# First full version of a four-layer pre-norm GNN kernel in raw Bass: dense adjacency build, SAGE, GCN and mean layers, then an edge-gated layer with batch norm

A Trainium2 kernel in raw Bass, reviewed for correctness before it was run.

## The reference

~~~python
import numpy as np
import jax
import jax.numpy as jnp
def _softmax(x, axis=-1):
    return jax.nn.softmax(x, axis=axis)
def _gelu(x):
    return jax.nn.gelu(x, approximate=True)
def _silu(x):
    return jax.nn.silu(x)
def _sigmoid(x):
    return jax.nn.sigmoid(x)
def _layernorm(x, axis=-1, eps=1e-05):
    m = jnp.mean(x, axis=axis, keepdims=True)
    v = jnp.var(x, axis=axis, keepdims=True)
    return (x - m) / jnp.sqrt(v + eps)
def _scatter_add(tgt, idx, src, axis=0):
    return tgt.at[idx].add(src)
def _segment_sum(src, seg, n):
    return jax.ops.segment_sum(src, seg, n)
kernel_name = 'mk_gnn_preln_d4_gnn_r32_33dd9b'
def setup_inputs(seed: int=0):
    np.random.seed(seed)
    _w = jnp.asarray
    def _rec_inputs():
        import jax
        import jax.numpy as jnp
        _gk = jax.random.key(seed)
        x = -0.000202 + 1 * jax.random.normal(jax.random.fold_in(_gk, 1), (3125, 64), jnp.float32)
        _s = jax.random.randint(jax.random.fold_in(_gk, 2), (50000,), 0, 3125, jnp.int32)
        _d = jax.random.randint(jax.random.fold_in(_gk, 3), (50000,), 0, 3125, jnp.int32)
        _loop = jnp.arange(3125, dtype=jnp.int32)
        src = jnp.concatenate([_s, _d, _loop])
        dst = jnp.concatenate([_d, _s, _loop])
        _o = jnp.argsort(dst, stable=True)
        src = src[_o]
        dst = dst[_o]
        edge_attr_16 = 0.000196303 + 1.00016 * jax.random.normal(jax.random.fold_in(_gk, 11), (103125, 16), jnp.float32)
        edge_attr_32 = 0.000189758 + 1.00013 * jax.random.normal(jax.random.fold_in(_gk, 12), (103125, 32), jnp.float32)
        return (x, src, dst, edge_attr_16, edge_attr_32)
    x, src, dst, edge_attr_16, edge_attr_32 = _rec_inputs()
    def _L0_gnn_setup():
        import jax, jax.numpy as jnp
        import numpy as np
        N_NODES = 3125
        N_EDGES = 50000
        IN_CH = 64
        OUT_CH = 64
        EDGE_DIM = 16
        key = jax.random.key(seed)
        ks = jax.random.split(key, 8)
        x = jax.random.normal(ks[0], (N_NODES, IN_CH), dtype=jnp.float32)
        edge_index = jax.random.randint(ks[1], (2, N_EDGES), 0, N_NODES, dtype=jnp.int64)
        edge_attr = jax.random.normal(ks[2], (N_EDGES, EDGE_DIM), dtype=jnp.float32)
        W_l = jax.random.normal(ks[3], (IN_CH, OUT_CH), dtype=jnp.float32) / np.sqrt(IN_CH)
        b_l = jnp.zeros((OUT_CH,), dtype=jnp.float32)
        W_r = jax.random.normal(ks[4], (IN_CH, OUT_CH), dtype=jnp.float32) / np.sqrt(IN_CH)
        W_e = jax.random.normal(ks[5], (EDGE_DIM, OUT_CH), dtype=jnp.float32) / np.sqrt(EDGE_DIM)
        b_e = jax.random.normal(ks[6], (OUT_CH,), dtype=jnp.float32) * 0.01
        return {'x': x, 'edge_index': edge_index, 'edge_attr': edge_attr, 'W_l': W_l, 'b_l': b_l, 'W_r': W_r, 'W_e': W_e, 'b_e': b_e}
    _L0_gnn_all = _L0_gnn_setup()
    _L0_gnn_in = {k: v for k, v in _L0_gnn_all.items() if k in ('W_l', 'b_l', 'W_r', 'W_e', 'b_e')}
    del _L0_gnn_all
    def _L1_gnn_setup():
        import jax, jax.numpy as jnp
        import numpy as np
        N_NODES = 3125
        N_EDGES = 50000
        IN_CH = 64
        OUT_CH = 64
        key = jax.random.key(seed)
        k_x, k_e, k_w, k_b = jax.random.split(key, 4)
        x = jax.random.normal(k_x, (N_NODES, IN_CH), dtype=jnp.float32)
        edge_index = jax.random.randint(k_e, (2, N_EDGES), 0, N_NODES, dtype=jnp.int64)
        limit = float(np.sqrt(6.0 / (IN_CH + OUT_CH)))
        W = jax.random.uniform(k_w, (IN_CH, OUT_CH), dtype=jnp.float32, minval=-limit, maxval=limit)
        b = jnp.zeros((OUT_CH,), dtype=jnp.float32)
        return {'x': x, 'edge_index': edge_index, 'W': W, 'b': b}
    _L1_gnn_all = _L1_gnn_setup()
    _L1_gnn_in = {k: v for k, v in _L1_gnn_all.items() if k in ('W', 'b')}
    del _L1_gnn_all
    def _L2_gnn_setup():
        import jax, jax.numpy as jnp
        import numpy as np
        N_NODES = 50000
        N_EDGES = 25000
        N_FEAT = 64
        N_LAYERS = 3
        key = jax.random.key(seed)
        k1, k2, k3 = jax.random.split(key, 3)
        x = jax.random.normal(k1, (N_NODES, N_FEAT), dtype=jnp.float32)
        edge_index = jax.random.randint(k2, (2, N_EDGES), 0, N_NODES, dtype=jnp.int64)
        bound = 1.0 / np.sqrt(N_FEAT)
        weights = jax.random.uniform(k3, (N_LAYERS, N_FEAT, N_FEAT), dtype=jnp.float32, minval=-bound, maxval=bound)
        return {'x': x, 'edge_index': edge_index, 'weights': weights}
    _L2_gnn_all = _L2_gnn_setup()
    _L2_gnn_in = {k: v for k, v in _L2_gnn_all.items() if k in ('weights',)}
    del _L2_gnn_all
    def _L3_gnn_setup():
        import jax, jax.numpy as jnp
        import numpy as np
        N_NODES = 3125
        N_EDGES = 50000
        NODE_F = 64
        EDGE_F = 32
        BN_EPS = 1e-05
        key = jax.random.key(seed)
        ks = jax.random.split(key, 8)
        in_dim = 2 * NODE_F + EDGE_F
        scale = 1.0 / np.sqrt(in_dim)
        return {'node_attrs': jax.random.normal(ks[0], (N_NODES, NODE_F), jnp.float32), 'edge_index': jax.random.randint(ks[1], (2, N_EDGES), 0, N_NODES, jnp.int64), 'edge_attrs': jax.random.normal(ks[2], (N_EDGES, EDGE_F), jnp.float32), 'W_f': jax.random.normal(ks[3], (in_dim, NODE_F), jnp.float32) * scale, 'b_f': jnp.zeros((NODE_F,), jnp.float32), 'W_s': jax.random.normal(ks[4], (in_dim, NODE_F), jnp.float32) * scale, 'b_s': jnp.zeros((NODE_F,), jnp.float32), 'gamma': jnp.ones((NODE_F,), jnp.float32), 'beta': jnp.zeros((NODE_F,), jnp.float32)}
    _L3_gnn_all = _L3_gnn_setup()
    _L3_gnn_in = {k: v for k, v in _L3_gnn_all.items() if k in ('W_f', 'b_f', 'W_s', 'b_s', 'gamma', 'beta')}
    del _L3_gnn_all
    return {'x': x, 'src': src, 'dst': dst, 'edge_attr_16': edge_attr_16, 'edge_attr_32': edge_attr_32, 'L0_gnn_W_l': _L0_gnn_in['W_l'], 'L0_gnn_b_l': _L0_gnn_in['b_l'], 'L0_gnn_W_r': _L0_gnn_in['W_r'], 'L0_gnn_W_e': _L0_gnn_in['W_e'], 'L0_gnn_b_e': _L0_gnn_in['b_e'], 'L1_gnn_W': _L1_gnn_in['W'], 'L1_gnn_b': _L1_gnn_in['b'], 'L2_gnn_weights': _L2_gnn_in['weights'], 'L3_gnn_W_f': _L3_gnn_in['W_f'], 'L3_gnn_b_f': _L3_gnn_in['b_f'], 'L3_gnn_W_s': _L3_gnn_in['W_s'], 'L3_gnn_b_s': _L3_gnn_in['b_s'], 'L3_gnn_gamma': _L3_gnn_in['gamma'], 'L3_gnn_beta': _L3_gnn_in['beta']}
def reference(x, src, dst, edge_attr_16, edge_attr_32, L0_gnn_W_l, L0_gnn_b_l, L0_gnn_W_r, L0_gnn_W_e, L0_gnn_b_e, L1_gnn_W, L1_gnn_b, L2_gnn_weights, L3_gnn_W_f, L3_gnn_b_f, L3_gnn_W_s, L3_gnn_b_s, L3_gnn_gamma, L3_gnn_beta):
    import jax
    import jax.numpy as jnp
    def _L0_gnn_ref(x, edge_index, edge_attr, W_l, b_l, W_r, W_e, b_e):
        import jax, jax.numpy as jnp
        import numpy as np
        N_NODES = 3125
        N_EDGES = 50000
        IN_CH = 64
        OUT_CH = 64
        EDGE_DIM = 16
        N = x.shape[0]
        row, col = (edge_index[0], edge_index[1])
        x_j = x[row]
        agg = jax.ops.segment_sum(x_j, col, num_segments=N)
        cnt = jax.ops.segment_sum(jnp.ones((row.shape[0],), x.dtype), col, num_segments=N)
        mean = agg / jnp.maximum(cnt, 1.0)[:, None]
        out = mean @ W_l + b_l + x @ W_r
        e = edge_attr @ W_e + b_e
        out = out + jnp.zeros_like(out).at[col].set(e)
        return out
    def _L1_gnn_ref(x, edge_index, W, b):
        import jax, jax.numpy as jnp
        import numpy as np
        N_NODES = 3125
        N_EDGES = 50000
        IN_CH = 64
        OUT_CH = 64
        N = x.shape[0]
        loop = jnp.arange(N, dtype=edge_index.dtype)
        src = jnp.concatenate([edge_index[0], loop])
        dst = jnp.concatenate([edge_index[1], loop])
        ew = jnp.ones(src.shape[0], dtype=x.dtype)
        deg = jax.ops.segment_sum(ew, dst, num_segments=N)
        dinv = jnp.where(deg > 0, jax.lax.rsqrt(deg), jnp.zeros_like(deg))
        norm = dinv[src] * dinv[dst]
        h = x @ W
        msg = h[src] * norm[:, None]
        out = jax.ops.segment_sum(msg, dst, num_segments=N)
        return out + b
    def _L2_gnn_ref(x, edge_index, weights):
        import jax, jax.numpy as jnp
        import numpy as np
        N_NODES = 50000
        N_EDGES = 25000
        N_FEAT = 64
        N_LAYERS = 3
        n = x.shape[0]
        self_idx = jnp.arange(n, dtype=edge_index.dtype)
        src = jnp.concatenate([edge_index[0], self_idx])
        dst = jnp.concatenate([edge_index[1], self_idx])
        deg = jax.ops.segment_sum(jnp.ones(src.shape[0], dtype=x.dtype), dst, num_segments=n)
        inv_deg = (1.0 / jnp.maximum(deg, 1.0))[:, None]
        for l in range(weights.shape[0]):
            agg = jax.ops.segment_sum(x[src], dst, num_segments=n) * inv_deg
            x = agg @ weights[l].T
        return x
    def _L3_gnn_ref(node_attrs, edge_index, edge_attrs, W_f, b_f, W_s, b_s, gamma, beta):
        import jax, jax.numpy as jnp
        import numpy as np
        N_NODES = 3125
        N_EDGES = 50000
        NODE_F = 64
        EDGE_F = 32
        BN_EPS = 1e-05
        source, target = (edge_index[0], edge_index[1])
        x_i = node_attrs[source]
        x_j = node_attrs[target]
        z = jnp.concatenate([x_i, x_j, edge_attrs], axis=-1)
        h = jax.nn.sigmoid(z @ W_f + b_f) * jax.nn.softplus(z @ W_s + b_s)
        message = jax.ops.segment_sum(h, source, num_segments=node_attrs.shape[0])
        mean = jnp.mean(message, axis=0)
        var = jnp.mean((message - mean) ** 2, axis=0)
        normed = (message - mean) * jax.lax.rsqrt(var + BN_EPS) * gamma + beta
        return node_attrs + normed
    edge_index = jnp.stack([src, dst])
    h = jnp.maximum(_layernorm(x, axis=-1), 0.0)
    x = x + _L0_gnn_ref(h, edge_index, edge_attr_16, L0_gnn_W_l, L0_gnn_b_l, L0_gnn_W_r, L0_gnn_W_e, L0_gnn_b_e)
    h = jnp.maximum(_layernorm(x, axis=-1), 0.0)
    x = x + _L1_gnn_ref(h, edge_index, L1_gnn_W, L1_gnn_b)
    h = jnp.maximum(_layernorm(x, axis=-1), 0.0)
    x = x + _L2_gnn_ref(h, edge_index, L2_gnn_weights)
    h = jnp.maximum(_layernorm(x, axis=-1), 0.0)
    x = x + _L3_gnn_ref(h, edge_index, edge_attr_32, L3_gnn_W_f, L3_gnn_b_f, L3_gnn_W_s, L3_gnn_b_s, L3_gnn_gamma, L3_gnn_beta)
    return x
_drawn_inputs = setup_inputs
def setup_inputs(seed=0):
    import zlib
    import numpy as np
    out = dict(_drawn_inputs(seed))
    spreads = {'L0_gnn_b_l': (0.0, 0.1),
     'L1_gnn_b': (0.0, 0.1),
     'L3_gnn_b_f': (0.0, 0.8),
     'L3_gnn_b_s': (0.0, 0.8),
     'L3_gnn_gamma': (1.0, 0.2),
     'L3_gnn_beta': (0.0, 0.275)}
    factors = {'L0_gnn_b_e': 8.0}
    for name, (base, spread) in spreads.items():
        noise = np.random.default_rng([zlib.crc32(name.encode()), seed]).standard_normal(out[name].shape)
        drawn = base * np.exp(spread * noise) if base else spread * noise
        out[name] = jnp.asarray(drawn.astype(out[name].dtype))
    for name, factor in factors.items():
        out[name] = (out[name] * factor).astype(out[name].dtype)
    return out
~~~

## The kernel

A first version; none has passed the check yet.

The kernel turns the dst-sorted edge list into a dense bf16 count matrix in SBUF, built by one-hot matmuls per destination tile. It runs the SAGE, GCN and three mean-aggregation steps as matmuls against that matrix, with activations split into three bf16 parts to keep fp32 accuracy. The edge-gated layer gathers two projected node tables by indirect DMA, forms sigmoid times softplus on ScalarE and VectorE, and scatters with one-hot matmuls into PSUM. Batch norm and the residual sum close the kernel, with every cross-engine order held by hand-placed semaphores.

~~~python
import concourse.bass as bass
from concourse import mybir
from concourse.bass import ds
from contextlib import ExitStack
N_NODES = 3125
FEAT = 64
N_EDGES = 103125
P = 128
TILES = -(-N_NODES // P)
NPAD = TILES * P
LAST = N_NODES - (TILES - 1) * P
CHUNKS = -(-N_EDGES // (8 * P)) * 8
PAIRS = CHUNKS // 2
PAIRS_PER_ROW = 4
PAIR_ROWS = PAIRS // PAIRS_PER_ROW
QUADS = CHUNKS // 4
EDGE_F = 32
EDGE_D = 16
LAYERS = 5
GROUPS = -(-TILES // 4)
ECAT = EDGE_D + 2
PAD = 4095
ARENA = 18600
def gnn_program(nc, x, src_cols, dst_cols, dst_rows, e16, e32t, sage_wl, sage_bl, sage_wr, sage_we,
                sage_be, gcn_w, gcn_b, mean_wt, wf, bf_, ws, bs_, gamma, beta, out):
    f32, bf16, i32, i16 = mybir.dt.float32, mybir.dt.bfloat16, mybir.dt.int32, mybir.dt.int16
    ALU, ACT, AX = mybir.AluOpType, mybir.ActivationFunctionType, mybir.AxisListType
    table_p = nc.dram_tensor("table_p", [NPAD, 2 * FEAT], f32, kind="Internal").ap()
    table_q = nc.dram_tensor("table_q", [NPAD, 2 * FEAT], f32, kind="Internal").ap()
    with ExitStack() as ctx:
        def sb(name, shape, dt):
            return ctx.enter_context(nc.sbuf_tensor(name, shape, dt))
        def sem(name):
            return ctx.enter_context(nc.semaphore(name))
        adj = sb("adj", [P, TILES * NPAD], bf16)
        arena = sb("arena", [P, ARENA], bf16)
        A3 = adj[:, :].rearrange("p (k d) -> p k d", k=TILES)
        def views(base, wanted, limit):
            found, at = {}, 0
            for name, words, dt in wanted:
                v = base[:, at:at + 2 * words]
                found[name] = v if dt == bf16 else v.bitcast(dt)
                at += 2 * words
            assert at <= limit, at
            return found
        B = views(arena, [("node_iota", NPAD // 2, i16), ("srcf", CHUNKS, f32), ("dstf", CHUNKS, f32),
                          ("oh_src", NPAD, bf16), ("oh_dst", P, bf16), ("later", CHUNKS, f32),
                          ("flag_ids", CHUNKS * 3 // 2, bf16), ("zeros", 256, bf16)], ARENA)
        oh_src = B["oh_src"].rearrange("p (s n) -> p s n", s=2)
        oh_dst = B["oh_dst"].rearrange("p (s n) -> p s n", s=2)
        flag_ids = B["flag_ids"].rearrange("p (c k) -> p c k", k=3)
        S = views(adj, [("src_i", CHUNKS, i32), ("dst_i", CHUNKS, i32), ("drow", 2 * 512, i32),
                        ("ids_i", CHUNKS * 3, i32), ("ids", CHUNKS * 3 // 2, bf16), ("junk", P, bf16),
                        ("pair_dst", PAIRS_PER_ROW * 256, i32)], TILES * NPAD)
        L = views(arena, [("x", TILES * FEAT, f32), ("h", TILES * FEAT, f32), ("t", TILES * FEAT, f32),
                          ("y12", TILES * FEAT, bf16), ("y3", TILES * 33, bf16),
                          ("t12", 1024, f32), ("t3", 1024, f32)], ARENA)
        xs, hs, ts = (L[k].rearrange("p (t f) -> p t f", f=FEAT) for k in ("x", "h", "t"))
        y12 = L["y12"].rearrange("p (t f) -> p t f", f=2 * FEAT)
        y3 = L["y3"].rearrange("p (t f) -> p t f", f=66)
        t12 = L["t12"].rearrange("p (s n) -> p s n", s=2)
        t3 = L["t3"].rearrange("p (s n) -> p s n", s=2)
        SLOTS = 8
        M = views(adj, [("node_iota", NPAD // 2, i16), ("srcf", CHUNKS, f32), ("src_i", CHUNKS, i32),
                        ("dst_i", CHUNKS, i32), ("oh", SLOTS * NPAD // 2, bf16), ("e_t", 2 * 512, f32),
                        ("gp", 2 * 512, f32), ("gq", 2 * 512, f32), ("z", 2 * 512, f32),
                        ("en", 2 * 256, f32), ("ab", 2 * 256, f32), ("ln", 2 * 256, f32),
                        ("hm", 2 * 256, f32), ("m1", 256, bf16), ("m2", 256, bf16), ("m3", 256, bf16),
                        ("msg", TILES * FEAT, f32), ("pq", 2 * 256, f32), ("zeros", 256, bf16),
                        ("now", 16, i32)], TILES * NPAD)
        ident = sb("ident", [P, P], f32)
        ident16 = sb("ident16", [P, P], bf16)
        after = sb("after", [P, P], f32)
        ones = sb("ones", [P, P], f32)
        last_id = sb("last_id", [P, TILES], f32)
        cnt = sb("cnt", [P, TILES], f32)
        scale = sb("scale", [P, 3, TILES], f32)
        stat = sb("stat", [P, 3, TILES], f32)
        gat_i = sb("gat_i", [P, TILES], i32)
        w12 = sb("w12", [P, LAYERS, 65], f32)
        w3 = sb("w3", [65, LAYERS, 65], f32)
        wroot = sb("wroot", [FEAT, FEAT], f32)
        wlast = sb("wlast", [ECAT, FEAT], f32)
        wpq = sb("wpq", [FEAT, 4 * FEAT], f32)
        bpq = sb("bpq", [1, 4 * FEAT], f32)
        ecat = sb("ecat", [P, TILES, ECAT], f32)
        wedge = sb("wedge", [EDGE_F, 2 * FEAT], f32)
        vecs = sb("vecs", [P, 3, FEAT], f32)
        bounds = sb("bounds", [P, 2 * PAIRS_PER_ROW], f32)
        tgrid = sb("tgrid", [P, 2, TILES], f32)
        pnum = sb("pnum", [P, 2, PAIRS_PER_ROW], f32)
        hit = sb("hit", [P, PAIRS_PER_ROW, 2, TILES], f32)
        ext = sb("ext", [2 * TILES, 1], f32)
        row = sb("row", [1, 5, TILES], f32)
        trip = sb("trip", [1, 3, TILES], i32)
        tmp_i = sb("tmp_i", [P, P], i32)
        bn = sb("bn", [P, 3, FEAT], f32)
        eps = sb("eps", [P, 1], f32)
        ps = ctx.enter_context(nc.psum_tensor("ps", [P, 8 * 512], f32))
        def bank(b, n=512):
            return ps[:, 512 * b:512 * b + n]
        adj_acc = ps[:, 0:NPAD]
        last_acc = ps[:, 7 * 512:7 * 512 + 1]
        s_const = sem("s_const"); s_const_v = sem("s_const_v"); s_w = sem("s_w"); s_in = sem("s_in")
        s_wz = sem("s_wz")
        s_ch = sem("s_ch")
        s_drow = [sem(f"s_drow{b}") for b in range(2)]; s_drow_free = sem("s_drow_free")
        s_pair = sem("s_pair"); s_hit = sem("s_hit"); s_hitT = sem("s_hitT"); s_ext = sem("s_ext")
        s_extT = sem("s_extT"); s_trip = sem("s_trip"); s_ready = sem("s_ready")
        s_oh = sem("s_oh"); s_chunk = sem("s_chunk"); s_tile = sem("s_tile"); s_merge = sem("s_merge"); s_lastz = sem("s_lastz")
        s_adj_v = sem("s_adj_v"); s_adj_a = sem("s_adj_a")
        s_x = sem("s_x"); s_gat = sem("s_gat"); s_e16 = sem("s_e16")
        s_var = sem("s_var"); s_std = sem("s_std"); s_y = sem("s_y"); s_agg = sem("s_agg")
        s_t12 = sem("s_t12"); s_t3 = sem("s_t3"); s_proj = sem("s_proj"); s_used = sem("s_used")
        s_cat = sem("s_cat"); s_catT = sem("s_catT"); s_catS = sem("s_catS"); s_catO = sem("s_catO")
        s_catU = sem("s_catU")
        s_pq = [sem(f"s_pq{b}") for b in range(2)]; s_io3 = sem("s_io3"); s_idx3 = sem("s_idx3"); s_in3 = sem("s_in3")
        s_et = [sem(f"s_et{b}") for b in range(2)]; s_g = [sem(f"s_g{b}") for b in range(2)]
        s_z = sem("s_z"); s_add1 = sem("s_add1"); s_add = sem("s_add"); s_en = sem("s_en"); s_ab = sem("s_ab")
        s_e2 = sem("s_e2"); s_ln = sem("s_ln"); s_one = sem("s_one"); s_rcp = sem("s_rcp"); s_mx = sem("s_mx")
        s_hm = sem("s_hm"); s_m1 = sem("s_m1"); s_r1 = sem("s_r1"); s_m2 = sem("s_m2"); s_m3 = sem("s_m3")
        s_oh3 = sem("s_oh3"); s_sc = sem("s_sc"); s_now = sem("s_now"); s_go = sem("s_go"); s_z3 = sem("s_z3");
        s_msg = sem("s_msg"); s_sum = sem("s_sum"); s_sq = sem("s_sq"); s_sqs = sem("s_sqs")
        s_bnv = sem("s_bnv"); s_bns = sem("s_bns"); s_fin = sem("s_fin"); s_out = sem("s_out")
        block = ctx.enter_context(nc.Block())
        def tile_trip(eng, t):
            first = eng.value_load(trip[0:1, 0, ds(t, 1)], min_val=0, max_val=PAIRS - 1)
            count = eng.value_load(trip[0:1, 1, ds(t, 1)], min_val=1, max_val=PAIRS)
            before = eng.value_load(trip[0:1, 2, ds(t, 1)], min_val=0, max_val=PAIRS * TILES)
            return first, count, before
        def chunk_of(first, j, a):
            c = nc.s_assert_within((first + j) * 2 + a, 0, CHUNKS - 1,
                                   skip_runtime_bounds_check_because="a tile's pairs end at its last pair")
            return ds(c, 1)
        n_weights = 0
        @block.sync
        def _(sp):
            nonlocal n_weights
            sp.dma_start(S["dst_i"], dst_cols).then_inc(s_in, 16)
            sp.dma_start(S["src_i"], src_cols).then_inc(s_in, 16)
            sp.dma_start(S["pair_dst"][0:PAIR_ROWS, :],
                         dst_rows.rearrange("(r q) e -> r (q e)", r=PAIR_ROWS)).then_inc(s_pair, 16)
            dflat = dst_rows.rearrange("c e -> (c e)")
            with sp.Fori(0, QUADS // 2) as i:
                for b in range(2):
                    sp.wait_ge(s_drow_free, 2 * i + b + 1)
                    sp.dma_start(S["drow"][:, 512 * b:512 * (b + 1)],
                                 dflat[ds(i * 1024 + 512 * b, 512)].partition_broadcast(P)).then_inc(s_drow[b], 16)
            sp.wait_ge(s_wz, 1)
            w_list = [sage_wl, gcn_w] + [mean_wt[64 * l:64 * (l + 1), :] for l in range(3)]
            moves = []
            for l, w in enumerate(w_list):
                moves += [(w12[0:64, l, 0:64], w), (w12[64:128, l, 0:64], w), (w3[0:64, l, 0:64], w)]
            moves += [(wroot[:, :], sage_wr), (wlast[0:16, :], sage_we), (wlast[16:17, :], sage_be),
                      (wlast[17:18, :], sage_bl)]
            for k, (w, b_row) in enumerate(((wf, bf_), (ws, bs_))):
                moves += [(wpq[0:64, 64 * k:64 * (k + 1)], w[0:64, :]),
                          (wpq[0:64, 128 + 64 * k:128 + 64 * (k + 1)], w[64:128, :]),
                          (bpq[:, 128 + 64 * k:128 + 64 * (k + 1)], b_row),
                          (wedge[:, 64 * k:64 * (k + 1)], w[128:160, :])]
            for k, v in enumerate((gcn_b, gamma, beta)):
                moves.append((vecs[:, k, :], v.rearrange("o f -> (o f)").partition_broadcast(P)))
            for to, of in moves:
                sp.dma_start(to, of).then_inc(s_w, 16)
            n_weights = len(moves)
            sp.wait_ge(s_adj_v, TILES + 1)
            sp.wait_ge(s_adj_a, TILES + 1)
            sp.dma_start(xs, x.rearrange("(t p) f -> p t f", p=P)).then_inc(s_x, 16)
            for t in range(TILES):
                sp.wait_ge(s_catU, GROUPS + t + 1)
                b = t % 2
                v = M["pq"][:, 256 * b:256 * (b + 1)]
                sp.dma_start(table_p[P * t:P * (t + 1), :], v[:, 0:128]).then_inc(s_pq[b], 16)
                sp.dma_start(table_q[P * t:P * (t + 1), :], v[:, 128:256]).then_inc(s_pq[b], 16)
            sp.dma_start(M["src_i"], src_cols).then_inc(s_in3, 16)
            sp.dma_start(M["dst_i"], dst_cols).then_inc(s_in3, 16)
            with sp.Fori(0, QUADS // 2) as i:
                for b in range(2):
                    sp.wait_ge(s_z, 2 * i + b + 1)
                    sp.dma_start(M["e_t"][0:EDGE_F, 512 * b:512 * (b + 1)],
                                 e32t[:, ds(i * 1024 + 512 * b, 512)]).then_inc(s_et[b], 16)
            sp.wait_ge(s_fin, 1)
            full = (TILES - 1) * P
            sp.dma_start(out[0:full, :].rearrange("(t p) f -> p t f", p=P), xs[:, 0:TILES - 1, :]).then_inc(s_out, 16)
            sp.dma_start(out[full:N_NODES, :], xs[0:LAST, TILES - 1, :]).then_inc(s_out, 16)
            sp.wait_ge(s_out, 32)
        @block.gpsimd
        def _(pool):
            g = nc.gpsimd
            g.iota(B["node_iota"], pattern=[[1, NPAD]], base=0, channel_multiplier=0)
            idv = S["ids_i"].rearrange("p (c k) -> p c k", k=3)
            g.iota(idv[:, :, 0], pattern=[[512, QUADS], [0, 4]], base=0, channel_multiplier=0)
            g.iota(idv[:, :, 1], pattern=[[0, QUADS], [128, 4]], base=0, channel_multiplier=0)
            g.iota(idv[:, :, 2], pattern=[[0, CHUNKS]], base=1, channel_multiplier=1)
            g.iota(tmp_i[:], pattern=[[1, P]], base=0, channel_multiplier=-1).then_inc(s_const, 1)
            pool.wait_ge(s_const_v, 1)
            g.iota(tmp_i[:, 0:25], pattern=[[P, TILES]], base=0, channel_multiplier=0)
            g.iota(tmp_i[:, 25:50], pattern=[[P, TILES]], base=P, channel_multiplier=0)
            g.iota(tmp_i[:, 50:54], pattern=[[1, 4]], base=1, channel_multiplier=4)
            g.iota(tmp_i[:, 54:58], pattern=[[-1, 4]], base=PAIRS, channel_multiplier=-4).then_inc(s_const, 1)
            pool.wait_ge(s_gat, 1)
            for t in range(TILES):
                g.indirect_dma_start(out=ecat[:, t, 0:EDGE_D], out_offset=None, in_=e16,
                                     in_offset=bass.IndirectOffsetOnAxis(ap=gat_i[:, t:t + 1], axis=0)
                                     ).then_inc(s_e16, 16)
            pool.wait_ge(s_used, LAYERS * GROUPS + 2)
            g.iota(M["node_iota"], pattern=[[1, NPAD]], base=0, channel_multiplier=0).then_inc(s_io3, 1)
            pool.wait_ge(s_idx3, 1)
            for b in range(2):
                pool.wait_ge(s_pq[b], 32 * ((TILES + 1 - b) // 2))
            with pool.Fori(0, QUADS // 2) as i:
                for b in range(2):
                    pool.wait_ge(s_add, 2 * i + b + 1)
                    now = M["now"][:, 8 * b:8 * b + 8]
                    g.tensor_copy(now[:, 0:4], M["src_i"][:, ds(i * 8 + 4 * b, 4)])
                    g.tensor_copy(now[:, 4:8], M["dst_i"][:, ds(i * 8 + 4 * b, 4)]).then_inc(s_now, 1)
                    pool.wait_ge(s_now, 2 * i + b + 1)
                    pool.sem_inc(s_go, 1)
                    for c in range(4):
                        o = 512 * b + 128 * c
                        g.indirect_dma_start(out=M["gp"][:, o:o + 128], out_offset=None, in_=table_p,
                                             in_offset=bass.IndirectOffsetOnAxis(ap=now[:, c:c + 1], axis=0)
                                             ).then_inc(s_g[b], 16)
                        g.indirect_dma_start(out=M["gq"][:, o:o + 128], out_offset=None, in_=table_q,
                                             in_offset=bass.IndirectOffsetOnAxis(ap=now[:, 4 + c:5 + c], axis=0)
                                             ).then_inc(s_g[b], 16)
        @block.vector
        def _(v):
            dve = nc.vector
            chain = [0]
            def link(ins):
                chain[0] += 1
                ins.then_inc(s_ch, 1)
                v.wait_ge(s_ch, chain[0])
            dve.memset(w12[:], 0.0)
            dve.memset(bpq[:], 0.0)
            link(dve.memset(w3[:], 0.0))
            dve.memset(w3[64:65, :, 64:65], 1.0).then_inc(s_wz, 1)
            dve.memset(ones[:], 1.0)
            dve.memset(eps[:], 1e-5)
            dve.memset(last_id[:], 0.0)
            dve.memset(B["zeros"], 0.0)
            v.wait_ge(s_const, 1)
            dve.tensor_scalar(ident[:], tmp_i[:], 0.0, None, ALU.is_equal)
            dve.tensor_scalar(ident16[:], tmp_i[:], 0.0, None, ALU.is_equal)
            dve.tensor_copy(S["ids"], S["ids_i"])
            dve.tensor_scalar(after[:], tmp_i[:], 0.0, None, ALU.is_gt).then_inc(s_const_v, 1)
            v.wait_ge(s_in, 32)
            dve.tensor_copy(B["srcf"], S["src_i"])
            link(dve.tensor_copy(B["dstf"], S["dst_i"]))
            v.wait_ge(s_const, 2)
            dve.tensor_copy(tgrid[:, :, :], tmp_i[:, 0:50].rearrange("p (a t) -> p a t", a=2))
            dve.tensor_copy(pnum[:, :, :], tmp_i[:, 50:58].rearrange("p (a t) -> p a t", a=2))
            v.wait_ge(s_pair, 16)
            pd = S["pair_dst"][0:PAIR_ROWS, :].rearrange("p (q e) -> p q e", q=PAIRS_PER_ROW)
            dve.tensor_reduce(bounds[0:PAIR_ROWS, 0:4], pd, AX.X, ALU.min)
            link(dve.tensor_reduce(bounds[0:PAIR_ROWS, 4:8], pd, AX.X, ALU.max))
            r = slice(0, PAIR_ROWS)
            for q in range(PAIRS_PER_ROW):
                link(dve.tensor_scalar(hit[r, q, 0, :], tgrid[r, 0, :], bounds[r, 4 + q:5 + q], None, ALU.is_le))
                link(dve.scalar_tensor_tensor(hit[r, q, 0, :], tgrid[r, 1, :], bounds[r, q:q + 1], hit[r, q, 0, :],
                                              ALU.is_gt, ALU.mult))
                dve.tensor_scalar(hit[r, q, 1, :], hit[r, q, 0, :], pnum[r, 0, q:q + 1], None, ALU.mult).then_inc(s_ch, 1)
                chain[0] += 1
                v.wait_ge(s_ch, chain[0])
                link(dve.tensor_scalar(hit[r, q, 0, :], hit[r, q, 0, :], pnum[r, 1, q:q + 1], None, ALU.mult))
            dve.memset(row[:, 4, :], 0.0).then_inc(s_hit, 1)
            v.wait_ge(s_hitT, 1)
            dve.tensor_reduce(ext[:, :], ps[0:2 * TILES, 0:PAIR_ROWS * 4], AX.X, ALU.max).then_inc(s_ext, 1)
            v.wait_ge(s_extT, 1)
            er = ps[0:1, 512:512 + 2 * TILES]
            link(dve.tensor_scalar(row[:, 0, :], er[:, 0:TILES], -1.0, float(PAIRS), ALU.mult, ALU.add))
            link(dve.tensor_scalar(row[:, 0, :], row[:, 0, :], float(PAIRS - 1), None, ALU.min))
            link(dve.tensor_tensor(row[:, 1, :], er[:, TILES:2 * TILES], row[:, 0, :], ALU.subtract))
            link(dve.tensor_scalar(row[:, 1, :], row[:, 1, :], 1.0, None, ALU.max))
            link(dve.tensor_tensor_scan(row[:, 2, :], row[:, 1, :], row[:, 4, :], 0.0, ALU.add, ALU.add))
            link(dve.tensor_tensor(row[:, 3, :], row[:, 2, :], row[:, 1, :], ALU.subtract))
            dve.tensor_copy(trip[:, 0:2, :], row[:, 0:2, :])
            link(dve.tensor_copy(trip[:, 2, :], row[:, 3, :]))
            v.sem_inc(s_drow_free, 2)
            with v.Fori(0, QUADS // 2) as i:
                for b in range(2):
                    v.wait_ge(s_drow[b], i * 16 + 16)
                    for c in range(4):
                        col = ds(i * 8 + (4 * b + c), 1)
                        ins = dve.scalar_tensor_tensor(
                            S["junk"][:, 128 * (c % 2):128 * (c % 2) + 128],
                            S["drow"][:, 512 * b + 128 * c:512 * b + 128 * c + 128], B["dstf"][:, col], after[:],
                            ALU.is_equal, ALU.mult, accum_out=B["later"][:, col])
                        ins.then_inc(s_merge, 1)
                        v.wait_ge(s_merge, i * 8 + (4 * b + c + 1))
                    v.sem_inc(s_drow_free, 1)
            m0 = CHUNKS
            link(dve.tensor_scalar(B["later"], B["later"], 0.0, None, ALU.is_equal))
            link(dve.tensor_tensor(flag_ids, S["ids"].rearrange("p (c k) -> p c k", k=3),
                                   B["later"].unsqueeze(2).broadcast_to([P, CHUNKS, 3]), ALU.mult))
            dve.memset(last_acc, 0.0).then_inc(s_lastz, 1)
            v.wait_ge(s_lastz, 1)
            v.sem_inc(s_adj_v, 1)
            v.sem_inc(s_ready, 1)
            def merge(t, wait_for):
                v.wait_ge(s_merge, wait_for)
                dve.tensor_tensor(last_id[:, ds(t, 1)], last_id[:, ds(t, 1)], last_acc,
                                  ALU.max).then_inc(s_merge, 1)
            with v.Fori(0, TILES) as t:
                first, count, before = tile_trip(v, t)
                with v.Fori(0, count) as j:
                    for a in range(2):
                        v.wait_ge(s_chunk, (before + j) * 2 + (a + 1))
                        merge(t, (before + j) * 2 + t * 2 + (m0 + a))
                        col = chunk_of(first, j, a)
                        dve.tensor_scalar(oh_src[:, a, :], B["node_iota"], B["srcf"][:, col], None, ALU.is_equal)
                        dve.tensor_scalar(oh_dst[:, a, :], B["node_iota"][:, ds(t * P, P)], B["dstf"][:, col],
                                          None, ALU.is_equal).then_inc(s_oh, 1)
                for a in range(2):
                    v.wait_ge(s_chunk, (before + count) * 2 + (a + 1))
                    merge(t, (before + count) * 2 + t * 2 + (m0 + a))
                v.wait_ge(s_merge, (before + count) * 2 + t * 2 + (m0 + 2))
                dve.memset(last_acc, 0.0).then_inc(s_lastz, 1)
                v.wait_ge(s_lastz, t + 2)
                v.wait_ge(s_tile, t + 1)
                dve.tensor_copy(A3[:, 16:TILES, ds(t * P, P)],
                                ps[:, 2048:NPAD].rearrange("p (k d) -> p k d", d=P)).then_inc(s_adj_v, 1)
            v.wait_ge(s_adj_v, TILES + 1)
            v.wait_ge(s_adj_a, TILES + 1)
            v.wait_ge(s_w, 16 * n_weights)
            link(dve.tensor_scalar(stat[:, 0, :], last_id[:], -1.0, 0.0, ALU.add, ALU.max))
            dve.tensor_copy(gat_i[:], stat[:, 0, :]).then_inc(s_gat, 1)
            link(dve.tensor_scalar(stat[:, 1, :], last_id[:], 0.0, None, ALU.is_gt))
            dve.memset(ecat[:, :, EDGE_D + 1:ECAT], 1.0)
            link(dve.tensor_copy(ecat[:, :, EDGE_D], stat[:, 1, :]))
            v.wait_ge(s_x, 16)
            wide = [P, TILES, FEAT]
            def over(s):
                return s.unsqueeze(2).broadcast_to(wide)
            n_std = [0]
            def layernorm_relu():
                link(dve.tensor_reduce(stat[:, 0, :], xs, AX.X, ALU.add))
                link(dve.tensor_scalar(stat[:, 0, :], stat[:, 0, :], -1.0 / FEAT, None, ALU.mult))
                link(dve.tensor_tensor(hs, xs, over(stat[:, 0, :]), ALU.add))
                link(dve.tensor_tensor(ts, hs, hs, ALU.mult))
                link(dve.tensor_reduce(stat[:, 1, :], ts, AX.X, ALU.add))
                dve.tensor_scalar(stat[:, 1, :], stat[:, 1, :], 1.0 / FEAT, 1e-5, ALU.mult, ALU.add).then_inc(s_var, 1)
                n_std[0] += 1
                v.wait_ge(s_std, n_std[0])
                link(dve.reciprocal(stat[:, 2, :], stat[:, 2, :]))
                link(dve.tensor_tensor(hs, hs, over(stat[:, 2, :]), ALU.mult))
                link(dve.tensor_scalar(hs, hs, 0.0, None, ALU.max))
            def split_y(y, l):
                link(dve.tensor_copy(y12[:, :, 0:FEAT], y))
                link(dve.tensor_tensor(ts, y, y12[:, :, 0:FEAT], ALU.subtract))
                link(dve.tensor_copy(y12[:, :, FEAT:2 * FEAT], ts))
                dve.tensor_tensor(y3[:, :, 0:FEAT], ts, y12[:, :, FEAT:2 * FEAT], ALU.subtract).then_inc(s_y, 1)
            link(dve.memset(y3[:, :, FEAT:FEAT + 2], 1.0))
            ps3 = [bank(2), bank(3)]
            po = [bank(4), bank(5)]
            for l in range(LAYERS):
                if l in (0, 1, 2):
                    layernorm_relu()
                if l == 0:
                    split_y(hs, l)
                elif l == 1:
                    link(dve.tensor_tensor(ts, hs, over(scale[:, 1, :]), ALU.mult))
                    split_y(ts, l)
                elif l == 2:
                    split_y(hs, l)
                else:
                    split_y(ts, l)
                for g in range(GROUPS):
                    b, n = g % 2, min(4, TILES - 4 * g)
                    G = GROUPS * l + g
                    v.wait_ge(s_agg, G + 1)
                    if G >= 2:
                        v.wait_ge(s_proj, G - 1)
                    dve.tensor_copy(t3[0:65, b, 0:P * n], ps3[b][0:65, 0:P * n]).then_inc(s_t3, 1)
                    v.wait_ge(s_proj, G + 1)
                    o = po[b].rearrange("p (t w) -> p t w", w=P)
                    tt = slice(4 * g, 4 * g + n)
                    sc = scale[:, min(l, 2), tt]
                    if l == 0:
                        link(dve.tensor_copy(cnt[:, tt], o[:, 0:n, 64]))
                        link(dve.tensor_scalar(scale[:, 0, tt], cnt[:, tt], 1.0, None, ALU.max))
                        link(dve.reciprocal(scale[:, 0, tt], scale[:, 0, tt]))
                    dve.tensor_tensor(ts[:, tt, :], o[:, 0:n, 0:FEAT], sc.unsqueeze(2).broadcast_to([P, n, FEAT]),
                                      ALU.mult).then_inc(s_used, 1)
                v.wait_ge(s_used, GROUPS * (l + 1) + 2)
                if l == 0:
                    v.wait_ge(s_e16, 16 * TILES)
                    dve.tensor_tensor(ecat[:, :, 0:EDGE_D], ecat[:, :, 0:EDGE_D],
                                      ecat[:, :, EDGE_D:EDGE_D + 1].broadcast_to([P, TILES, EDGE_D]),
                                      ALU.mult).then_inc(s_cat, 1)
                    d24 = adj[:, 0:(TILES - 1) * (NPAD + P)].rearrange("p (k d) -> p k d", k=TILES - 1)[:, :, 0:P]
                    link(dve.tensor_tensor(d24, d24, ident16[:, :].unsqueeze(1).broadcast_to([P, TILES - 1, P]), ALU.add))
                    dl = A3[:, TILES - 1, NPAD - P:NPAD]
                    link(dve.tensor_tensor(dl, dl, ident16[:, :], ALU.add))
                    link(dve.tensor_scalar(scale[:, 2, :], cnt[:, :], 1.0, None, ALU.add))
                    link(dve.reciprocal(scale[:, 2, :], scale[:, 2, :]))
                    dve.tensor_copy(stat[:, 1, :], scale[:, 2, :]).then_inc(s_var, 1)
                    n_std[0] += 1
                    v.wait_ge(s_std, n_std[0])
                    link(dve.tensor_copy(scale[:, 1, :], stat[:, 2, :]))
                    link(dve.tensor_tensor(xs, xs, ts, ALU.add))
                    for g in range(GROUPS):
                        n = min(4, TILES - 4 * g)
                        v.wait_ge(s_catO, g + 1)
                        dve.tensor_tensor(xs[:, 4 * g:4 * g + n, :], xs[:, 4 * g:4 * g + n, :],
                                          bank(0, FEAT * n).rearrange("p (t f) -> p t f", f=FEAT),
                                          ALU.add).then_inc(s_catU, 1)
                    v.wait_ge(s_catU, GROUPS)
                elif l == 1:
                    link(dve.tensor_tensor(xs, xs, ts, ALU.add))
                    link(dve.tensor_tensor(xs, xs, vecs[:, 0:1, :].broadcast_to(wide), ALU.add))
                elif l == 4:
                    link(dve.tensor_tensor(xs, xs, ts, ALU.add))
            layernorm_relu()
            v.sem_inc(s_cat, 1)
            for t in range(TILES):
                b = t % 2
                v.wait_ge(s_catO, GROUPS + t + 1)
                if t >= 2:
                    v.wait_ge(s_pq[b], 32 * (t // 2))
                dve.tensor_copy(M["pq"][:, 256 * b:256 * (b + 1)], bank(b, 256)).then_inc(s_catU, 1)
            v.wait_ge(s_in3, 32)
            v.wait_ge(s_io3, 1)
            link(dve.tensor_copy(M["srcf"], M["src_i"]))
            link(dve.memset(M["zeros"], 0.0))
            link(dve.tensor_scalar(M["dst_i"], M["dst_i"], float(N_NODES - 1), None, ALU.min))
            dve.tensor_scalar(M["src_i"], M["src_i"], float(N_NODES - 1), None, ALU.min).then_inc(s_idx3, 1)
            v.sem_inc(s_add, 2)
            v.wait_ge(s_idx3, 1)
            with v.Fori(0, QUADS // 2) as i:
                for b in range(2):
                    q = i * 2 + b
                    def half(name, lo=0, n=256):
                        return M[name][:, n * b + lo:n * b + lo + n]
                    def one_hot(c):
                        slot = 4 * b + c
                        v.wait_ge(s_sc, i * 8 + (4 * b + c + 1))
                        dve.tensor_scalar(M["oh"][:, slot * NPAD:(slot + 1) * NPAD], M["node_iota"],
                                          M["srcf"][:, ds(i * 8 + 4 * b + c, 1)], None,
                                          ALU.is_equal).then_inc(s_oh3, 1)
                    zb = M["z"][:, 512 * b:512 * (b + 1)]
                    v.wait_ge(s_z, q + 3)
                    v.wait_ge(s_g[b], i * 128 + 128)
                    dve.tensor_tensor(zb, M["gp"][:, 512 * b:512 * (b + 1)], bank(4 + b), ALU.add).then_inc(s_add1, 1)
                    v.wait_ge(s_add1, q + 1)
                    dve.tensor_tensor(zb, zb, M["gq"][:, 512 * b:512 * (b + 1)], ALU.add).then_inc(s_add, 1)
                    one_hot(0)
                    one_hot(1)
                    z3 = zb.rearrange("p (c w) -> p c w", w=P)
                    en, ab, ln, hm = (half(k).rearrange("p (c w) -> p c w", w=FEAT) for k in ("en", "ab", "ln", "hm"))
                    v.wait_ge(s_en, q + 1)
                    dve.tensor_scalar(en, en, 1.0, None, ALU.add).then_inc(s_one, 1)
                    v.wait_ge(s_ln, q + 1)
                    dve.scalar_tensor_tensor(ln, z3[:, :, FEAT:P], 0.0, ln, ALU.max, ALU.add).then_inc(s_mx, 1)
                    v.wait_ge(s_one, q + 1)
                    dve.reciprocal(en, en).then_inc(s_rcp, 1)
                    v.wait_ge(s_mx, q + 1)
                    v.wait_ge(s_rcp, q + 1)
                    dve.tensor_tensor(hm, en, ln, ALU.mult).then_inc(s_hm, 1)
                    one_hot(2)
                    m1 = M["m1"][:, 256 * b:256 * (b + 1)]
                    m2 = M["m2"][:, 256 * b:256 * (b + 1)]
                    m3 = M["m3"][:, 256 * b:256 * (b + 1)]
                    v.wait_ge(s_m1, q + 1)
                    dve.tensor_tensor(half("hm"), half("hm"), m1, ALU.subtract).then_inc(s_r1, 1)
                    one_hot(3)
                    v.wait_ge(s_m2, q + 1)
                    dve.tensor_tensor(m3, half("hm"), m2, ALU.subtract).then_inc(s_m3, 1)
            v.wait_ge(s_tile, TILES + 1)
            msg = M["msg"].rearrange("p (t f) -> p t f", f=FEAT)
            dve.tensor_copy(M["msg"], ps[:, 0:TILES * FEAT]).then_inc(s_msg, 1)
            v.wait_ge(s_sum, 1)
            link(dve.tensor_scalar(bn[:, 0, :], bank(6, FEAT), -1.0 / N_NODES, None, ALU.mult))
            link(dve.tensor_tensor(msg, msg, bn[:, 0:1, :].broadcast_to(wide), ALU.add))
            dve.tensor_tensor(ts, msg, msg, ALU.mult).then_inc(s_sq, 1)
            v.wait_ge(s_sqs, 1)
            dve.tensor_scalar(bn[:, 1, :], bank(7, FEAT), 1.0 / N_NODES, 1e-5, ALU.mult, ALU.add).then_inc(s_bnv, 1)
            v.wait_ge(s_bns, 1)
            link(dve.reciprocal(bn[:, 2, :], bn[:, 2, :]))
            link(dve.tensor_tensor(bn[:, 2, :], bn[:, 2, :], vecs[:, 1, :], ALU.mult))
            link(dve.tensor_tensor(msg, msg, bn[:, 2:3, :].broadcast_to(wide), ALU.mult))
            link(dve.tensor_tensor(msg, msg, vecs[:, 2:3, :].broadcast_to(wide), ALU.add))
            dve.tensor_tensor(xs, xs, msg, ALU.add).then_inc(s_fin, 1)
        @block.scalar
        def _(act):
            a = nc.scalar
            a.preload_act_table(ACT.Sqrt)
            act.wait_ge(s_ready, 1)
            act.sem_inc(s_adj_a, 1)
            with act.Fori(0, TILES) as t:
                act.wait_ge(s_tile, t + 1)
                a.copy(A3[:, 0:16, ds(t * P, P)],
                       ps[:, 0:2048].rearrange("p (k d) -> p k d", d=P)).then_inc(s_adj_a, 1)
            n_var = [0]
            def root():
                n_var[0] += 1
                act.wait_ge(s_var, n_var[0])
                a.activation(stat[:, 2, :], stat[:, 1, :], ACT.Sqrt).then_inc(s_std, 1)
            def cat_group(at, with_last):
                g = at % GROUPS
                b, n = g % 2, min(4, TILES - 4 * g)
                act.wait_ge(s_catT, at + 1)
                if with_last:
                    a.copy(t3[0:ECAT, b, 0:P * n], bank(7)[0:ECAT, 0:P * n])
                a.copy(t12[0:FEAT, b, 0:P * n], bank(6)[0:FEAT, 0:P * n]).then_inc(s_catS, 1)
            for l in range(LAYERS):
                if l < 3:
                    root()
                for g in range(GROUPS):
                    b, n = g % 2, min(4, TILES - 4 * g)
                    G = GROUPS * l + g
                    act.wait_ge(s_agg, G + 1)
                    if G >= 2:
                        act.wait_ge(s_proj, G - 1)
                    a.copy(t12[:, b, 0:P * n], bank(b, P * n)).then_inc(s_t12, 1)
                if l == 0:
                    root()
                    for g in range(GROUPS):
                        cat_group(g, True)
            root()
            for g in range(GROUPS):
                cat_group(GROUPS + g, False)
            a.preload_act_table_set("natural_log_exp_and_others")
            with act.Fori(0, QUADS // 2) as i:
                for b in range(2):
                    q = i * 2 + b
                    def half(name):
                        return M[name][:, 256 * b:256 * (b + 1)].rearrange("p (c w) -> p c w", w=FEAT)
                    z3 = M["z"][:, 512 * b:512 * (b + 1)].rearrange("p (c w) -> p c w", w=P)
                    act.wait_ge(s_add, q + 3)
                    a.activation(half("en"), z3[:, :, 0:FEAT], ACT.Exp, scale=-1.0).then_inc(s_en, 1)
                    a.activation(half("ab"), z3[:, :, FEAT:P], ACT.Abs).then_inc(s_ab, 1)
                    act.wait_ge(s_ab, q + 1)
                    a.activation(half("ab"), half("ab"), ACT.Exp, scale=-1.0).then_inc(s_e2, 1)
                    act.wait_ge(s_e2, q + 1)
                    a.activation(half("ln"), half("ab"), ACT.Ln, bias=1.0).then_inc(s_ln, 1)
                    act.wait_ge(s_hm, q + 1)
                    act.wait_ge(s_sc, q * 4 + 4)
                    a.copy(M["m1"][:, 256 * b:256 * (b + 1)], M["hm"][:, 256 * b:256 * (b + 1)]).then_inc(s_m1, 1)
                    act.wait_ge(s_r1, q + 1)
                    a.copy(M["m2"][:, 256 * b:256 * (b + 1)], M["hm"][:, 256 * b:256 * (b + 1)]).then_inc(s_m2, 1)
            act.wait_ge(s_bnv, 1)
            a.activation(bn[:, 2, :], bn[:, 1, :], ACT.Sqrt).then_inc(s_bns, 1)
        @block.tensor
        def _(pe):
            mm = nc.tensor.matmul
            pe.wait_ge(s_hit, 1)
            r = slice(0, PAIR_ROWS)
            for q in range(PAIRS_PER_ROW):
                last = mm(ps[0:2 * TILES, q * PAIR_ROWS:(q + 1) * PAIR_ROWS],
                          hit[r, q, :, :].rearrange("p a t -> p (a t)"), ident[r, 0:PAIR_ROWS], start=True, stop=True)
            last.then_inc(s_hitT, 1)
            pe.wait_ge(s_ext, 1)
            mm(ps[0:1, 512:512 + 2 * TILES], ext[:, :], ident[0:2 * TILES, 0:2 * TILES], start=True,
               stop=True).then_inc(s_extT, 1)
            pe.wait_ge(s_ready, 1)
            pe.wait_ge(s_const_v, 1)
            pe.sem_inc(s_chunk, 2)
            zl = B["zeros"][:, 0:P]
            zr = B["zeros"][:, 0:512]
            with pe.Fori(0, TILES) as t:
                first, count, before = tile_trip(pe, t)
                pe.wait_ge(s_adj_a, t + 1)
                pe.wait_ge(s_adj_v, t + 1)
                for k in range(7):
                    n = min(512, NPAD - 512 * k)
                    mm(bank(k, n), zl, zr[:, 0:n], start=True, stop=False)
                with pe.Fori(0, count) as j:
                    for a in range(2):
                        pe.wait_ge(s_oh, (before + j) * 2 + (a + 1))
                        for k in range(TILES):
                            mm(adj_acc[:, P * k:P * (k + 1)], oh_src[:, a, P * k:P * (k + 1)], oh_dst[:, a, :],
                               start=False, stop=False)
                        pe.wait_ge(s_merge, (before + j) * 2 + t * 2 + (CHUNKS + a + 2))
                        for k in range(3):
                            last = mm(last_acc, oh_dst[:, a, :],
                                      flag_ids[:, chunk_of(first, j, a), k], start=(k == 0), stop=(k == 2))
                        last.then_inc(s_chunk, 1)
                for k in range(7):
                    last = mm(ps[:, 512 * k:512 * k + 1], zl, zr[:, 0:1], start=False, stop=True)
                last.then_inc(s_tile, 1)
            def aggregate(l, g):
                b, n = g % 2, min(4, TILES - 4 * g) * P
                G = GROUPS * l + g
                if G >= 2:
                    pe.wait_ge(s_t12, G - 1)
                    pe.wait_ge(s_t3, G - 1)
                for k in range(TILES):
                    mm(bank(b, n), y12[:, k, :], A3[:, k, 512 * g:512 * g + n], start=(k == 0), stop=(k == TILES - 1))
                for k in range(TILES):
                    last = mm(bank(2 + b)[0:65, 0:n], y3[:, k, 0:65], A3[:, k, 512 * g:512 * g + n],
                              start=(k == 0), stop=(k == TILES - 1))
                last.then_inc(s_agg, 1)
            def project(l, g):
                b = g % 2
                G = GROUPS * l + g
                pe.wait_ge(s_t12, G + 1)
                pe.wait_ge(s_t3, G + 1)
                pe.wait_ge(s_used, G + 1)
                for i in range(min(4, TILES - 4 * g)):
                    o = ps[:, 512 * (4 + b) + P * i:512 * (4 + b) + P * i + 65]
                    mm(o, t12[:, b, P * i:P * (i + 1)], w12[:, l, :], start=True, stop=False)
                    last = mm(o, t3[0:65, b, P * i:P * (i + 1)], w3[:, l, :], start=False, stop=True)
                last.then_inc(s_proj, 1)
            def cat_group(at, with_last):
                g = at % GROUPS
                n = min(4, TILES - 4 * g)
                for i in range(n):
                    last = nc.tensor.transpose(bank(6)[0:FEAT, P * i:P * (i + 1)], hs[:, 4 * g + i, :], ident[:, :])
                    if with_last:
                        last = nc.tensor.transpose(bank(7)[0:ECAT, P * i:P * (i + 1)], ecat[:, 4 * g + i, :], ident[:, :])
                last.then_inc(s_catT, 1)
                pe.wait_ge(s_catS, at + 1)
            pe.wait_ge(s_w, 16 * n_weights)
            pe.sem_inc(s_used, 2)
            for l in range(LAYERS):
                pe.wait_ge(s_y, l + 1)
                if l == 1:
                    pe.wait_ge(s_catU, GROUPS)
                for g in range(GROUPS):
                    aggregate(l, g)
                    if g:
                        project(l, g - 1)
                project(l, GROUPS - 1)
                if l == 0:
                    pe.wait_ge(s_cat, 1)
                    for g in range(GROUPS):
                        b, n = g % 2, min(4, TILES - 4 * g)
                        cat_group(g, True)
                        if g:
                            pe.wait_ge(s_catU, g)
                        for i in range(n):
                            o = bank(0)[:, FEAT * i:FEAT * (i + 1)]
                            mm(o, t12[0:FEAT, b, P * i:P * (i + 1)], wroot[:, :], start=True, stop=False)
                            last = mm(o, t3[0:ECAT, b, P * i:P * (i + 1)], wlast[:, :], start=False, stop=True)
                        last.then_inc(s_catO, 1)
            pe.wait_ge(s_cat, 2)
            for g in range(GROUPS):
                b, n = g % 2, min(4, TILES - 4 * g)
                cat_group(GROUPS + g, False)
                for i in range(n):
                    t = 4 * g + i
                    if t >= 2:
                        pe.wait_ge(s_catU, GROUPS + t - 1)
                    o = bank(t % 2, 4 * FEAT)
                    mm(o, t12[0:FEAT, b, P * i:P * (i + 1)], wpq[:, :], start=True, stop=False)
                    mm(o, ones[0:1, :], bpq[:, :], start=False, stop=True).then_inc(s_catO, 1)
            pe.wait_ge(s_catU, GROUPS + TILES)
            pe.wait_ge(s_idx3, 1)
            for k in range(4):
                mm(bank(k), M["zeros"][:, 0:P], M["zeros"][:, 0:512], start=True, stop=False)
            pe.sem_inc(s_z, 2)
            pe.sem_inc(s_sc, SLOTS)
            def attributes(q, b, trips):
                pe.wait_ge(s_et[b], trips * 16 + 16)
                pe.wait_ge(s_add, q + 1)
                for c in range(4):
                    last = mm(ps[:, 512 * (4 + b) + P * c:512 * (4 + b) + P * (c + 1)],
                              M["e_t"][0:EDGE_F, 512 * b + P * c:512 * b + P * (c + 1)], wedge[:, :],
                              start=True, stop=True)
                last.then_inc(s_z, 1)
            def scatter(q, b):
                pe.wait_ge(s_m3, q + 1)
                for c in range(4):
                    pe.wait_ge(s_oh3, q * 4 + (c + 1))
                    row0 = (4 * b + c) * NPAD
                    for k in range(TILES):
                        for part in ("m1", "m2", "m3"):
                            last = mm(ps[:, FEAT * k:FEAT * (k + 1)], M["oh"][:, row0 + P * k:row0 + P * (k + 1)],
                                      M[part][:, 256 * b + FEAT * c:256 * b + FEAT * (c + 1)], start=False, stop=False)
                    last.then_inc(s_sc, 1)
            attributes(0, 0, 0)
            with pe.Fori(0, QUADS // 2 - 1) as i:
                attributes(i * 2 + 1, 1, i)
                scatter(i * 2, 0)
                attributes(i * 2 + 2, 0, i + 1)
                scatter(i * 2 + 1, 1)
            attributes(QUADS - 1, 1, QUADS // 2 - 1)
            scatter(QUADS - 2, 0)
            scatter(QUADS - 1, 1)
            for k in range(4):
                last = mm(ps[:, 512 * k:512 * k + 1], M["zeros"][:, 0:P], M["zeros"][:, 0:1], start=False, stop=True)
            last.then_inc(s_tile, 1)
            msg = M["msg"].rearrange("p (t f) -> p t f", f=FEAT)
            pe.wait_ge(s_msg, 1)
            for t in range(TILES):
                last = mm(bank(6, FEAT), ones[:, :], msg[:, t, :], start=(t == 0), stop=(t == TILES - 1))
            last.then_inc(s_sum, 1)
            pe.wait_ge(s_sq, 1)
            for t in range(TILES):
                rows = P if t < TILES - 1 else LAST
                last = mm(bank(7, FEAT), ones[0:rows, :], ts[0:rows, t, :], start=(t == 0), stop=(t == TILES - 1))
            last.then_inc(s_sqs, 1)
def kernel(x, src, dst, edge_attr_16, edge_attr_32, L0_gnn_W_l, L0_gnn_b_l, L0_gnn_W_r, L0_gnn_W_e, L0_gnn_b_e,
           L1_gnn_W, L1_gnn_b, L2_gnn_weights, L3_gnn_W_f, L3_gnn_b_f, L3_gnn_W_s, L3_gnn_b_s, L3_gnn_gamma,
           L3_gnn_beta):
    import numpy as np
    import concourse.bacc as bacc
    from concourse.bass_utils import run_bass_kernel_spmd
    def padded(a, size, value):
        a = np.asarray(a)
        wide = np.full((size,) + a.shape[1:], value, a.dtype)
        wide[:a.shape[0]] = a
        return wide
    src_rows = padded(src, CHUNKS * P, PAD).reshape(CHUNKS, P)
    dst_rows = padded(dst, CHUNKS * P, PAD).reshape(CHUNKS, P)
    row = lambda a: np.asarray(a).reshape(1, FEAT)
    w2 = np.asarray(L2_gnn_weights)
    arrays = {
        "x": padded(x, NPAD, 0),
        "src_cols": src_rows.T, "dst_cols": dst_rows.T, "dst_rows": dst_rows,
        "e16": edge_attr_16, "e32t": padded(edge_attr_32, CHUNKS * P, 0).T,
        "sage_wl": L0_gnn_W_l, "sage_bl": row(L0_gnn_b_l), "sage_wr": L0_gnn_W_r, "sage_we": L0_gnn_W_e,
        "sage_be": row(L0_gnn_b_e), "gcn_w": L1_gnn_W, "gcn_b": row(L1_gnn_b),
        "mean_wt": w2.transpose(0, 2, 1).reshape(3 * FEAT, FEAT),
        "wf": L3_gnn_W_f, "bf": row(L3_gnn_b_f), "ws": L3_gnn_W_s, "bs": row(L3_gnn_b_s),
        "gamma": row(L3_gnn_gamma), "beta": row(L3_gnn_beta),
    }
    arrays = {f"in_{k}": np.ascontiguousarray(a) for k, a in arrays.items()}
    nc = bacc.Bacc("TRN2", target_bir_lowering=False, num_devices=1)
    args = [nc.dram_tensor(k, a.shape, mybir.dt.from_np(a.dtype), kind="ExternalInput").ap()
            for k, a in arrays.items()]
    args.append(nc.dram_tensor("out_x", (N_NODES, FEAT), mybir.dt.float32, kind="ExternalOutput").ap())
    gnn_program(nc, *args)
    result = run_bass_kernel_spmd(nc, [arrays], core_ids=[0])
    return result.results[0]["out_x"]
~~~

## The check

The check is the build for the chip, then a run in the instruction-level simulator with its race detector on. The run must end, and the outputs must be finite and agree with the reference within bounds. The ways it can end:

A. it passes
B. a data race: two accesses to the same memory (SBUF, PSUM or DRAM) that nothing orders, a PSUM bank conflict among them
C. a semaphore race: a wait that different increments can meet, or an increment or clear that is not ordered with a wait and can change what the wait sees
D. deadlock or hang: instructions wait on each other for ever, whether the build finds the cycle, the simulator stops, or the run times out
E. NaN or inf turns up in an output or on the way
F. wrong values: finite, but they differ from the reference by more than the check allows
G. a read of memory that was never written or still holds another tile's data, or an access out of bounds
H. the build refuses the kernel: no space, an operand or instruction that the hardware rules do not allow, or a check of the builder such as low-precision accumulation
I. the chip stops the program with an error

## The review, before the run

Constants: TILES 25, NPAD 3200, CHUNKS 808, PAIRS 404, PAIR_ROWS 101, QUADS 202, GROUPS 7, LAST 53.

**Space.** `adj` takes 160000 B, `arena` 37200 B and the small tensors about 14 KB, roughly 211.3 KB per partition. The Trainium skill's SBUF page gives about 208 KiB (212992 B) usable, so it fits narrowly. The views end at 17640 (B) and 18546 (L), both under 18600.

**Adjacency loop.**
- `s_merge` starts at 808 and each tile adds 2·count+2, so the wait `(before + j) * 2 + t * 2 + (m0 + a)` equals the value left by the previous merge.
- At chunk n, PE waits for n+2t+810. That is the vector slot n+1 merge, which needs only chunk n-1, so `last_acc` is never overwritten early and there is no cycle.
- One-hot slot reuse waits until chunk n-2 is done.
- VectorE copies banks 4–6, ScalarE banks 0–3, and bank 7 holds `last_acc`. PE re-zeroes only after both `s_adj_*` reach t+1.

**Tile ranges.** Pair 402 has a maximum of 4095 from padding but hits only tile 24. Pair 403 hits nothing. First, count and prefix are exact small integers.

**Aliasing.** S is last read before `s_ready`. B is last read before `s_tile` 25, and `xs` loads after both `s_adj` waits. M is written only after `s_used` reaches 37 or later.

**Dense layers.**
- GROUPS is odd, so G=6 and G=7 both use b=0, and the G-2 waits alone would not cover that.
- `project(l, GROUPS - 1)` waits for both copies, and `s_y` follows vector's `s_used` wait, so the boundary is ordered.
- The five `s_var`/`s_std` exchanges match ScalarE's five `root()` calls before the edge loop.
- Mean scale, `cnt + 1`, the diagonal add, the transposed weights and the GCN bias agree with the reference.

**Edge loop.**
- `s_z` and `s_add` start at 2 and `s_sc` at 8. Waits q+3, q+1 and 4q+4 give two-deep z, e_t and gather buffers and eight one-hot slots.
- `s_g[b]` gains 8·16=128 per trip and is waited in full.
- PE runs scatter(q-2) before attributes(q), so vector's `one_hot` waits are always met.
- `hm`, `m1`, `m2` and `m3` reuse is covered by `s_m2`, `s_sc` and `s_hm`.
- Padded ids are clamped for the gathers but left at 4095 in `srcf`, so they scatter nothing.

**Initialisation.** Accumulated banks get a start=True zero matmul over the whole region. Table rows, `y3` ones, `w3`, `bpq` and `last_id` are all set before use.

**Batch norm.** The sum runs over all rows, where padded messages are zero. The squares use `rows = LAST` on the final tile. Gamma and beta are in the right slots.

**Least trusted: the final residual.** `_L3_gnn_ref` ends with `return node_attrs + normed`, and its `node_attrs` argument is `h`, the normalised and rectified x. The caller adds that to `x`, so the output must be x + h + normed.

In the kernel, `xs` last changes before the tail at `elif l == 4`. The final `layernorm_relu()` then writes `hs`, which only the PE transposes read. The tail turns `msg` into normed·gamma + beta and ends with `dve.tensor_tensor(xs, xs, msg, ALU.add).then_inc(s_fin, 1)`.

No line adds `hs` to `xs` or `msg`, and the tables carry h only through `wpq`. The output lacks h: zero where the rectifier cut, otherwise of order one (mean near 0.4, up to about 3). That error is finite and far above rounding.

Residual build doubts are `accum_out` on `scalar_tensor_tensor` with a bf16 `junk` output, int16 `iota`, and register-addressed scalars and `value_load`.

Chances: A 3%, B 8%, C 4%, D 4%, E 2%, F 68%, G 3%, H 7%, I 1%.

Forecast: F

## The result

The version gave wrong values.

~~~text
output 0 (3125, 64): relative error 2.711e-01 (under 2e-2 is asked for); farthest at (2332, 2): 8.399015426635742 for 12.429039001464844
~~~

## The repair

A later version passed the same check. Against the failing version:

~~~diff
--- before.py
+++ after.py
@@ -467,6 +467,7 @@
                     one_hot(3)
                     v.wait_ge(s_m2, q + 1)
                     dve.tensor_tensor(m3, half("hm"), m2, ALU.subtract).then_inc(s_m3, 1)
+            link(dve.tensor_tensor(xs, xs, hs, ALU.add))
             v.wait_ge(s_tile, TILES + 1)
             msg = M["msg"].rearrange("p (t f) -> p t f", f=FEAT)
             dve.tensor_copy(M["msg"], ps[:, 0:TILES * FEAT]).then_inc(s_msg, 1)
~~~

## Why

**The fault.** The last layer has two residual additions, and the kernel carried out only one of them.

`_L3_gnn_ref` ends with `return node_attrs + normed`. The caller writes `x = x + _L3_gnn_ref(h, edge_index, edge_attr_32, ...)`, so `node_attrs` is `h`, the normalised and rectified x. The required output is therefore x + h + normed.

The other three layer functions return sums of aggregates, projections and biases, and none of them adds its untransformed input. For them, adding those terms into `xs` is correct.

**What the kernel computed.** After the mean layers, `elif l == 4:` adds `ts` into `xs`. The next `layernorm_relu()` reads `xs` and leaves h in `hs`.

From there `hs` has one use. `cat_group(GROUPS + g, False)` transposes it for the matmul with `wpq`, which fills the two gather tables. Those tables feed the sigmoid and softplus messages and hence `normed`. They do not carry h itself to the output.

The batch-norm tail turns `msg` into the reference's `normed`, gamma and beta included. The only later write to `xs` is `dve.tensor_tensor(xs, xs, msg, ALU.add).then_inc(s_fin, 1)`. The sync engine waits for `s_fin` and stores `xs`, so the stored value is x + normed.

**How the message follows.** Every output element is short by its own h, which is zero where the rectifier cut and positive elsewhere.

At (2332, 2) the message gives 8.399015 for 12.429039. The kernel's value is 4.030 too small, which is the sign a missing non-negative term gives. A row of 64 values normalised by its own deviation cannot exceed √63, about 7.94, so a value of 4.03 is possible as one of the largest entries of h.

The values are finite, and the run ended with a comparison rather than a race report or a hang.

**The repair.** The diff adds one line after VectorE's edge loop: `link(dve.tensor_tensor(xs, xs, hs, ALU.add))`. It supplies exactly the missing term, so it cures the arithmetic rather than silencing the check.

The line is safe where it stands:
- `hs` lies in `arena`. The edge loop's working tensors, the `M` views, lie in `adj`, so h survives the loop.
- After `layernorm_relu()` nothing writes `hs`. The batch-norm square goes to `ts`.
- Apart from VectorE's final in-place addition, `xs` has no other reader until the output DMAs, which wait for `s_fin`.
- `link` makes VectorE wait for this addition before it goes on, so the final in-place addition into `xs` sees the result.

No other line of the program changed, and the later version passed. The adjacency build, the dense layers, the gathers, the scatter, the batch norm and the semaphores were therefore acceptable to the check as first written.

**What is not settled.** No run prints h at (2332, 2), so equality with the 4.030 gap is inferred. How the relative error of 0.2711 is normalised is not shown, so that figure cannot be recomputed from the printed material.

## On a chip

The same wrong output would be expected on a chip, because the instruction that adds h is absent from the program and no timing or ordering is involved. This rests on the kernel's code and the reference; no chip run is shown.

## The review in hindsight

The forecast was right in letter and cause. The deciding step was to open `_L3_gnn_ref`, read `return node_attrs + normed`, and substitute the caller's argument `h` for `node_attrs`. The review then listed the writes to `xs` after `elif l == 4` and the readers of `hs`, and found "No line adds `hs` to `xs` or `msg`". The repair adds exactly that line.

One estimate was loose. The review put h at "mean near 0.4, up to about 3" without deriving the upper figure, while the reported gap is 4.030. The bound √63 for a normalised row of 64 would have allowed it. The slip did not affect the forecast, since a missing term of either size is finite and far above rounding.

The long passages on semaphores, aliasing and slot reuse found no fault there, and the later version passed with all of that code unchanged.

## What to carry to other kernels

When a kernel fuses several layers, expand each layer's return expression with the caller's actual arguments and count the terms that must reach the output. A layer that contains its own residual inside an outer one needs two additions, and the inner one may use the normalised input rather than the running x. Then list every write to the output buffer after its last known-good value and match each term to the write that carries it, since one write may carry several terms; a term that no write carries is a fault that no race detector will report.
